# A change to a kernel

A Trainium2 kernel in Tile. Each change is traced through the code before it is run; then its result is given, and at the end why.

## The inputs

The reference program's inputs, by name, type and shape:

~~~text
x: float32 [128, 32, 256]
ctx_1024: float32 [128, 257, 256]
L0_xattn_Wq: float32 [256, 256]
L0_xattn_bq: float32 [256]
L0_xattn_Wk: float32 [256, 256]
L0_xattn_bk: float32 [256]
L0_xattn_Wv: float32 [256, 256]
L0_xattn_bv: float32 [256]
L0_attn_Wq: float32 [128, 256]
L0_attn_bq: float32 [128]
L0_attn_Wk: float32 [128, 256]
L0_attn_bk: float32 [128]
L0_attn_Wv: float32 [128, 256]
L0_attn_bv: float32 [128]
L0_attn_Wo: float32 [256, 128]
L0_attn_bo: float32 [256]
L0_ffn_w1: float32 [1024, 256]
L0_ffn_w2: float32 [256, 1024]
L1_xattn_wq: float32 [16, 16, 16]
L1_xattn_bq: float32 [16, 16]
L1_xattn_wk: float32 [16, 16, 16]
L1_xattn_bk: float32 [16, 16]
L1_xattn_wv: float32 [16, 16, 16]
L1_xattn_bv: float32 [16, 16]
L1_xattn_wo: float32 [256, 256]
L1_xattn_bo: float32 [256]
L1_attn_Wq: float32 [256, 256]
L1_attn_bq: float32 [256]
L1_attn_Wk: float32 [256, 256]
L1_attn_bk: float32 [256]
L1_attn_Wv: float32 [256, 256]
L1_attn_bv: float32 [256]
L1_ffn_router_w: float32 [8, 256]
L1_ffn_w1: float32 [8, 256, 1024]
L1_ffn_w2: float32 [8, 1024, 256]
~~~

## The kernel

This version passes the check below. Parts that the changes do not touch are left out, as marked.

~~~python
from contextlib import ExitStack
import concourse.bass as bass
import concourse.tile as tile
from concourse import mybir
from concourse._compat import with_exitstack
from concourse.masks import make_identity
F32 = mybir.dt.float32
BF16 = mybir.dt.bfloat16
I32 = mybir.dt.int32
AF = mybir.ActivationFunctionType
ALU = mybir.AluOpType
AX = mybir.AxisListType
PSUM = bass.MemoryType.PSUM
DRAM = bass.MemoryType.DRAM
P = 128
D = 256
S = 32
NB = 4
SK = 257
NKC = 2
LK = NKC * P
NH = 16
FF = 1024
E = 8
# ... lines 25 to 28 left out
MAGIC = 12582912.0
EPS = 1e-5
# ... lines 31 to 38 left out
def rounds_of_tiles(together):
    per, most, pairs = [], 0, 0
# ... lines 41 to 47 left out
class Slots:
    def __init__(self, items):
        self.free = [(0.0, i, t) for i, t in enumerate(items)]
        self.waiting = []
class Thread:
    def __init__(self, work, rank, at):
        self.work, self.rank, self.at = work, rank, at
        self.ask = None
        self.done = None
        self.waiting = []
class Order:
    LAG = {"PE": 300.0, "DVE": 130.0, "ACT": 150.0, "POOL": 90.0, "SP": 3500.0}
# ... lines 60 to 62 left out
    def __init__(self):
        self.until = dict.fromkeys(self.LAG, 0.0)
        self.idle = lambda ns: None
        self.recent = []
        self.array = 0.0
        self.ready = []
        self.table = None
        self.now = None
    def thread(self, work, rank, at=None):
        t = Thread(work, rank, self.now.at if at is None else at)
        outer, self.now = self.now, t
        self.go_on(t, None)
        self.now = outer
        return t
    def give(self, slots, item):
        at = self.now.at
        if slots.waiting:
            t = min(slots.waiting, key=lambda t: t.rank)
            slots.waiting.remove(t)
            t.at = max(t.at, at)
            outer, self.now = self.now, t
            self.go_on(t, item)
            self.now = outer
        else:
            slots.free.append((at, len(slots.free), item))
    def go_on(self, t, value):
        while True:
            try:
                ask = t.work.send(value)
            except StopIteration:
                t.done = t.at
                for w in t.waiting:
                    w.at = max(w.at, t.at)
                    outer, self.now = self.now, w
                    self.go_on(w, None)
                    self.now = outer
                return
            value = None
            if isinstance(ask, Slots):
                if not ask.free:
                    ask.waiting.append(t)
                    return
                best = min(ask.free, key=lambda f: f[:2])
                ask.free.remove(best)
                t.at = max(t.at, best[0])
# ... lines 108 to 114 stand in the diff
                t.at = max(t.at, ask.done)
            else:
                t.ask = ask
                self.ready.append(t)
                return
    def keep_busy(self, begin):
        at, since = self.until["PE"], begin - self.WINDOW
# ... lines 122 to 124 left out
        ns = self.idle(min(begin - at, self.SHARE * self.WINDOW - took))
        if ns:
            self.recent.append((at, at + ns, self.array - array))
            self.until["PE"] = at + ns
            self.filled = getattr(self, "filled", 0) + ns
    WINDOW = 3400.0
# ... lines 131 to 168 left out
def perceiver(ctx: ExitStack, tc: tile.TileContext, a: dict, out: bass.AP):
    nc = tc.nc
    n_tok = a["x"].shape[0]
    G = n_tok // P
    TOGETHER = routed_together(G)
    CAP = capacity(n_tok)
    REG = region(n_tok)
    ROUNDS = rounds_of_tiles(TOGETHER)
    NT = max(ROUNDS)
    DUMP = E * REG
    NOBODY = DUMP + P
    n_slots = NOBODY + P
    const = ctx.enter_context(tc.tile_pool(name="const", bufs=1))
    dram = ctx.enter_context(tc.tile_pool(name="dram", bufs=1, space=DRAM))
    small = ctx.enter_context(tc.tile_pool(name="small", bufs=6))
    x_rows = dram.tile([n_tok + P, D], F32, name="x_rows")
    slot_ids = dram.tile([n_slots, IDW], I32, name="slot_ids")
    def cload(name, shape, dtype=F32, eng=None):
        t = const.tile(shape, dtype, name=name)
        (eng or nc.sync).dma_start(t, a[name])
# ... lines 189 to 205 stand in the diff
    ident = const.tile([P, P], F32, name="ident")
    make_identity(nc, ident)
    identb = const.tile([P, P], BF16, name="identb")
    nc.vector.tensor_copy(identb, ident)
    ones = const.tile([P, P], F32, name="ones")
    nc.gpsimd.memset(ones, 1.0)
    mhalf = const.tile([P, 1], F32, name="mhalf")
    nc.gpsimd.memset(mhalf, -0.5)
    def keep_where(t, pattern, base, mult, fill, op=ALU.is_ge):
# ... lines 215 to 217 left out
    def blocks(t, size, fill):
        keep_where(t, [[-S, NB], [0, size]], 0, 1, fill)
        keep_where(t, [[S, NB], [0, size]], S - 1, -1, fill)
# ... lines 221 to 243 left out
    own2 = const.tile([P, 2], F32, name="own2")
    nc.vector.tensor_tensor(own2, own4[:, 0:2], own4[:, 2:4], ALU.add)
    to_own = const.tile([P, 2, 2, 2, 2, 16], F32, name="to_own")
    nc.gpsimd.memset(to_own, 0.0)
    for c in range(2):
        for i in range(2):
            for h in range(2):
                lo = (2 * c + h) * S
                nc.gpsimd.memset(to_own[lo : lo + S, i, c, i, h, :], 1.0)
    before = const.tile([P, P], F32, name="before")
# ... lines 254 to 263 left out
    logits = const.tile([P, G, E], F32, name="logits")
    counts = const.tile([P, 2, E], F32, name="counts")
    nc.vector.memset(counts, 0.0)
    done = const.tile([P, E], F32, name="done")
    nc.vector.memset(done, 0.0)
    w1q = const.tile([P, 2, FF], BF16, name="w1q")
    w2q = const.tile([P, 8, D], BF16, name="w2q")
    wscale = const.tile([P, 2], F32, name="wscale")
    fold0 = const.tile([P, 2, D], F32, name="fold0")
    fold0_b = const.tile([P, 2], F32, name="fold0_b")
    fold0_u = const.tile([P, 2], F32, name="fold0_u")
    fold0_c = const.tile([P, 1], F32, name="fold0_c")
    foldl = const.tile([P, 2, D], F32, name="foldl")
    foldl_b = const.tile([P, 2], F32, name="foldl_b")
    foldl_c = const.tile([P, 1], F32, name="foldl_c")
    fold1 = const.tile([P, 2, P], F32, name="fold1")
    fold1_b = const.tile([P, 2, 2], F32, name="fold1_b")
    fold1_u = const.tile([P, 2, 8], F32, name="fold1_u")
# ... lines 282 to 367 stand in the diff
    LANES = min(6, G)
    order = Order()
    def matmul(out, lhsT, rhs, **how):
        nc.tensor.matmul(out, lhsT=lhsT, rhs=rhs, **how)
        k, m = lhsT.shape[0], lhsT.shape[-1]
        n = 1
        for size in rhs.shape[1:]:
            n *= size
        order.array += k * m / (P * P) * n / 2.4 * (4 if rhs.dtype == F32 else 1)
    ps_s = Slots([[ps_keep.tile([P, 2 * LK], F32, name=f"sps{r}") for r in range(4)]])
    ps_g = Slots([ps_keep.tile([P, 512], F32, name=f"ps{i}") for i in range(4)])
    probs = Slots([keep.tile([P, 4 * LK], F32, name=f"probs{i}") for i in range(2)])
    tokens = Slots([keep.tile([P, D], F32, name=f"x{i}") for i in range(8)])
    halves_w = Slots([keep.tile([P, 2 * FF], F32, name=f"w{i}") for i in range(3)])
    in_turn = Slots([None])
    rows_in = Slots([keep.tile([P, D], F32, name=f"xt{i}") for i in range(3)])
    rows_mid = Slots(
# ... lines 385 to 391 left out
    class Parts:
        def __init__(self, name, n, of, size):
            self.all = keep.tile([P, of * size], F32, name=f"{name}{n}")
            self.parts = [self.all[:, i * size : (i + 1) * size] for i in range(of)]
            self.back = 0
# ... lines 397 to 434 left out
    class Lane:
        part = {
# ... lines 437 to 439 left out
        def __init__(self, i):
            self.i, self.made = i, {}
        def __call__(self, name, *shape):
            if name in self.part:
                of, lo, n = self.part[name]
                t = self(of, 2 * D)[:, lo : lo + n]
                return t if len(shape) == 1 else t.rearrange(self.dims[len(shape)], **dict(zip("abcd", shape)))
            if name not in self.made:
                self.made[name] = keep.tile([P, *shape], F32, name=f"{name}_{self.i}")
            return self.made[name]
    lanes = Slots([Lane(i) for i in range(LANES)])
    def idle(ns):
        n = int(ns // 220)
        free = [f for f in ps_s.free if f[0] <= order.until["PE"]]
        if n < 1 or not free:
            return 0.0
        f = free[0]
        for i in range(n):
            matmul(f[2][i % 4][:, 0:P], lhsT=ones, rhs=bo1[:, 0:P], start=True, stop=True)
        ps_s.free[ps_s.free.index(f)] = (order.until["PE"] + 220.0 * n, *f[1:])
        return 220.0 * n
    order.idle = idle
    def pe(ns, emit):
        return [("PE", ns, emit)]
    def dve(ns, emit):
        return [("DVE", ns, emit)]
# ... lines 466 to 469 left out
    def either(by_dve, by_pool, emit):
        return [("DVE", by_dve, lambda: emit(nc.vector)), ("POOL", by_pool, lambda: emit(nc.gpsimd))]
    def copy(out, in_, n):
        return [
            ("ACT", 60 + 0.815 * n, lambda: nc.scalar.copy(out, in_)),
            ("DVE", 67 + 1.035 * n, lambda: nc.vector.tensor_copy(out, in_)),
        ]
    def less_magic(out, in_, n):
        return [
            ("ACT", 60 + 0.845 * n, lambda: nc.scalar.activation(out, in_, AF.Copy, bias=-MAGIC)),
            ("DVE", 67 + 1.035 * n, lambda: nc.vector.tensor_scalar(out, in_, MAGIC, None, ALU.subtract)),
        ]
    def load_context(b, got):
        kT = yield from taken_from(keysT)
        yield [("SP", 450, lambda: nc.sync.dma_start(kT[0], a["ctxT"][b]), None, 0.0)]
        kn = yield from taken_from(keys)
        yield [("SP", 450, lambda: nc.sync.dma_start(kn[0], a["ctx"][b]), None, 0.0)]
        got.append((kT, kn))
    def layernorm(ln, xg):
        st, mv, rstd, xn = ln("st", 6), ln("mv", 2), ln("rstd", 1), ln("xn", D)
        def stats():
            nc.vector.bn_stats(st, xg)
            nc.vector.bn_aggr(mv, st)
        yield dve(552, stats)
        def root():
# ... lines 495 to 501 stand in the diff
        ps = yield ps_g
        pt = ps[:, 0:D].rearrange("p (c t) -> p c t", c=2)
        def turn():
            for c in range(2):
                nc.tensor.transpose(pt[:, c, :], x[:, c * P : (c + 1) * P], ident)
        yield pe(221, turn)
        yield copy(t, pt, D)
        order.give(ps_g, ps)
        return t
    def over_tokens(col, n):
        return col.unsqueeze(2).to_broadcast([P, n, P])
    def plus_columns(out, in_, col):
        def chunks():
            for c in range(2):
                nc.scalar.activation(out[:, c, :], in_[:, c, :], AF.Identity, bias=col[:, c : c + 1])
        return [
            ("ACT", 500, chunks),
            ("DVE", 335, lambda: nc.vector.tensor_tensor(out, in_, over_tokens(col, 2), ALU.add)),
# ... lines 520 to 522 left out
    def plus_row(xg, row):
        yield either(332, 740, lambda e: e.tensor_tensor(xg, xg, row, ALU.add))
    def products(out, pairs):
        for n, (lhsT, rhs) in enumerate(pairs):
            matmul(out, lhsT=lhsT, rhs=rhs, start=n == 0, stop=n == len(pairs) - 1)
    def folded_queries(xnT, ps, w):
        for oc in range(2):
            products(
                ps[:, oc * P : (oc + 1) * P],
                [(w[:, kc, oc * P : (oc + 1) * P], xnT[:, kc, :]) for kc in range(2)],
            )
    def over_keys(out, e, n, at=None):
        ps = at or (yield ps_g)
        by_key = ps[:, 0 : n * LK].rearrange("p (n c t) -> p n c t", n=n, c=NKC)
        def turn():
# ... lines 538 to 544 stand in the diff
    def cross_attention_0(g, ln, rank, loaded, kv):
        xg = ln.x
        xn = yield from layernorm(ln, xg)
        xb = order.thread(plus_row(xg, bv0), rank)
        xnT = yield from transposed(ln, xn, "xnT")
        qT, qb, nm, sums, ri = ln("qT", 2, P), ln("qb", 1), ln("nm", 1), ln("sums", 1), ln("ri", 1)
        ps = yield ps_g
        cps = ps[:, 256:257]
# ... lines 553 to 558 stand in the diff
        order.give(ps_g, ps)
        yield loaded
        sps = yield ps_g
        def scores():
            for c in range(2):
                for b in range(NB):
# ... lines 565 to 569 left out
        for kT, _ in kv[0:NB]:
            give_back(keysT, kT)
        def top():
            nc.vector.tensor_reduce(nm, sps[:, 0:SK], AX.X, ALU.max, negate=True)
            nc.vector.tensor_scalar(nm, nm, qb, qb, ALU.subtract, ALU.add)
        yield dve(645, top)
# ... lines 576 to 587 left out
        inverted = order.thread(one_step(dve(150, invert)), order.now.rank)
# ... lines 589 to 594 left out
        def average():
            for c in range(NKC):
                for b in range(NB):
# ... lines 598 to 602 left out
        order.give(probsT, pT)
        for _, kn in kv[0:NB]:
            give_back(keys, kn)
        av, last = ln("xn", D), kv[NB]
        yield dve(395, lambda: nc.vector.scalar_tensor_tensor(av, last, p_last, aps[:, 0:D], ALU.mult, ALU.add))
# ... lines 608 to 613 stand in the diff
        yield inverted
        yield dve(395, lambda: nc.vector.scalar_tensor_tensor(xg, ops[:, 0:D], ri, xg, ALU.mult, ALU.add))
        order.give(ps_g, ops)
    def masked_softmax(ln, sps, mask, scale, qb=None):
        sm, mx, nm, sums, ri = ln("sm", P), ln("mx", 1), ln("nm", 1), ln("sums", 1), ln("ri", 1)
        def top():
            nc.vector.tensor_tensor_reduce(
                out=sm, in0=sps[:, 0:P], in1=mask, scale=1.0, scalar=-3.0e38, op0=ALU.add, op1=ALU.max, accum_out=mx
            )
            if qb is None:
                nc.vector.tensor_scalar_mul(nm, mx, -scale)
            else:
                nc.vector.tensor_scalar(mx, mx, qb, None, ALU.add)
                nc.vector.scalar_tensor_tensor(nm, mx, -scale, qb, ALU.mult, ALU.add)
        yield dve(400 if qb is None else 560, top)
        order.give(ps_g, sps)
        yield act(
            400, lambda: nc.scalar.activation(sm, sm, AF.Exp, bias=nm, scale=scale, accum_out=sums), "exp"
        )
        inverted = order.thread(one_step(dve(75, lambda: nc.vector.reciprocal(ri, sums))), order.now.rank)
        ps = yield ps_g
        pT = ln("pTa", P)
        yield pe(110, lambda: nc.tensor.transpose(ps[:, 0:P], sm, ident))
        yield copy(pT, ps[:, 0:P], P)
        order.give(ps_g, ps)
        return pT, ri, inverted
# ... lines 640 to 645 stand in the diff
        ps = yield ps_g
        qkp = ps[:, 0:D].rearrange("p (c t) -> p c t", c=2)
        vps = ps[:, D : D + P]
        def project():
            for n, w in enumerate((wqa, wka)):
                products(qkp[:, n, :], [(w[:, kc, :], xnT[:, kc, :]) for kc in range(2)])
            products(vps, [(xnT[:, kc, :], wva[:, kc, :]) for kc in range(2)])
        yield pe(1335, project)
        yield plus_columns(qkT, qkp, cols[:, 12:14])
        yield dve(199, lambda: nc.vector.tensor_tensor(v[:, 0:P], vps, rows[:, 0, 0:P], ALU.add))
        order.give(ps_g, ps)
        sps = yield ps_g
        yield pe(221, lambda: products(sps[:, 0:P], [(qkT[:, 0, :], qkT[:, 1, :])]))
        pT, ri, inverted = yield from masked_softmax(ln, sps, causal, 128.0**-0.5)
        ops = yield ps_g
        yield pe(221, lambda: products(ops[:, 0:P], [(v[:, 0:P], pT)]))
        yield copy(oT, ops[:, 0:P], P)
        order.give(ps_g, ops)
        yps = yield ps_g
        yield pe(326, lambda: products(yps[:, 0:D], [(oT, woa)]))
        yield xb
        yield inverted
        yield dve(395, lambda: nc.vector.scalar_tensor_tensor(xg, yps[:, 0:D], ri, xg, ALU.mult, ALU.add))
        order.give(ps_g, yps)
    def rounded(ln, v, n):
        am, sc, worth = ln("am", 1), ln("sc", 1), ln(f"worth{n}", 1)
        def scale():
            nc.vector.tensor_reduce(am, v, AX.X, ALU.max, apply_absolute_value=True)
# ... lines 674 to 685 stand in the diff
        ps = yield ps_g
        pt = ps[:, 0:D].rearrange("p (c t) -> p c t", c=2)
        def turn():
            for c in range(2):
                nc.tensor.transpose(pt[:, c, :], xn[:, c * P : (c + 1) * P], ident)
        yield pe(221, turn)
        yield less_magic(xqT, pt, D)
        order.give(ps_g, ps)
        def half(f):
            hps = yield ps_g
            yield pe(
                440, lambda: products(hps, [(xqT[:, kc, :], w1q[:, kc, f * 512 : (f + 1) * 512]) for kc in range(2)])
            )
            yield act(
                590, lambda: nc.scalar.activation(h[:, f * 512 : (f + 1) * 512], hps, AF.Gelu, scale=worth), "gelu"
            )
            order.give(ps_g, hps)
        other = order.thread(half(1), order.now.rank)
        yield from half(0)
        yield other
        worth = yield from rounded(ln, h, 1)
        def quarter(n):
            ps = yield ps_g
            pt = ps.rearrange("p (c t) -> p c t", c=4)
            def turn():
                for c in range(4):
                    nc.tensor.transpose(pt[:, c, :], h[:, (4 * n + c) * P : (4 * n + c + 1) * P], ident)
            yield pe(388, turn)
            yield less_magic(hqT[:, 4 * n : 4 * n + 4, :], pt, 512)
            order.give(ps_g, ps)
        other = order.thread(quarter(1), order.now.rank)
# ... lines 717 to 719 left out
        yield pe(800, lambda: products(yps[:, 0:D], [(hqT[:, fc, :], w2q[:, fc, :]) for fc in range(8)]))
        order.give(ffn, buf)
        yield dve(395, lambda: nc.vector.scalar_tensor_tensor(xg, yps[:, 0:D], worth, xg, ALU.mult, ALU.add))
        order.give(ps_g, yps)
# ... lines 724 to 729 stand in the diff
        qb, last = qbl[:, 0], qbl[:, 1]
        ps = yield ps_g
        cps = ps[:, D : D + NH]
        def queries():
            for c in range(2):
                products(ps[:, c * P : (c + 1) * P], [(fold1[:, c, :], xnT[:, c, :])])
                products(cps[:, 8 * c : 8 * c + 8], [(xnT[:, c, :], fold1_u[:, c, :])])
        yield pe(888, queries)
        yield dve(85, lambda: nc.vector.tensor_tensor(qb_tok, cps, fold1_c, ALU.add))
        spread = ln("spread", 4, NB, 4)
        def moved():
            yield dve(
                137,
                lambda: nc.vector.tensor_tensor(
                    spread, qb_tok.rearrange("p (ch r) -> p ch r", ch=4).unsqueeze(2).to_broadcast([P, 4, NB, 4]),
                    own_b.unsqueeze(1).unsqueeze(3).to_broadcast([P, 4, NB, 4]), ALU.mult,
# ... lines 746 to 790 left out
        def pair(n):
# ... lines 792 to 794 left out
            for j, b in enumerate(bs):
                yield loaded[b]
                kT = kv[b][0][0]
                def scores():
                    for r in range(4):
                        for c in range(2):
                            matmul(
# ... lines 802 to 804 left out
                                start=True, stop=True, tile_position=(32 * r, 64 * c),
# ... lines 806 to 811 left out
            def top(s):
                for r in range(2 * s, 2 * s + 2):
                    nc.vector.tensor_reduce(nm[:, :, r], sps[r].rearrange("p (j k) -> p j k", j=2), AX.X, ALU.max)
                at = nm[:, :, 2 * s : 2 * s + 2]
                nc.vector.scalar_tensor_tensor(
# ... lines 817 to 823 stand in the diff
                    yield t
                if hf["avp"] is None:
                    def taken():
                        hf["avp"] = yield ps_g
                    if not hf["asked"]:
                        hf["asked"].append(order.thread(taken(), order.now.rank))
                    yield hf["asked"][0]
                avp = hf["avp"].rearrange("p (s b n) -> p s b n", s=2, b=NB)
                for j, b in enumerate(bs):
                    def products_of_keys():
                        for k in range(NKC):
                            for c in range(2):
                                for i in range(2):
                                    lo = 32 * (2 * c + i)
                                    matmul(
                                        avp[lo : lo + 32, s, b, :],
# ... lines 840 to 845 left out
            def half(s):
# ... lines 847 to 889 left out
        def over_top():
            nc.vector.tensor_tensor(nms, nms, qb, ALU.subtract)
            nc.vector.tensor_tensor(p_l, last, qb, ALU.add)
# ... lines 893 to 896 left out
        def inverse():
            nc.vector.tensor_tensor(sums, sums, by_r, ALU.add)
            nc.vector.reciprocal(ri[:, 0], sums)
# ... lines 900 to 902 left out
        rx = e[:, 0 : 4 * LK].rearrange("p (w n q) -> p w n q", w=2, q=S)
        for w in range(2):
            yield either(
                598, 1280,
                lambda e: e.tensor_tensor(
                    rx[:, w], ri[:, w].rearrange("p i s b -> p (i s b)").unsqueeze(2).to_broadcast([P, 16, S]),
                    same_q.unsqueeze(1).to_broadcast([P, 16, S]), ALU.mult,
                ),
# ... lines 911 to 929 stand in the diff
        yield dve(
            333,
            lambda: nc.vector.tensor_tensor(
                al.rearrange("p (n q) -> p n q", q=S), rps[:, D : 2 * D].rearrange("p (n q) -> p n q", q=S),
                last_v[:, g].rearrange("p s b -> p (s b)").unsqueeze(2).to_broadcast([P, 8, S]), ALU.mult,
            ),
        )
        order.give(ps_g, rps)
        yield either(332, 740, lambda e: e.tensor_tensor(aR, aR, al, ALU.add))
        ops = yield ps_g
        yield pe(757, lambda: products(ops[:, 0:D], [(aR[:, s * P : (s + 1) * P], wvo1[:, s, :]) for s in range(2)]))
        yield xb
        yield dve(335, lambda: nc.vector.tensor_tensor(xg, ops[:, 0:D], xg, ALU.add))
        order.give(ps_g, ops)
    def self_attention_1(g, ln):
# ... lines 945 to 950 stand in the diff
        yield plus_columns(qT, ps[:, 0:D].rearrange("p (c t) -> p c t", c=2), foldl_b)
        order.give(ps_g, ps)
        sps = yield ps_g
        yield pe(440, lambda: products(sps[:, 0:P], [(qT[:, oc, :], xnT[:, oc, :]) for oc in range(2)]))
        vps = yield ps_g
        yield pe(765, lambda: products(vps[:, 0 : D + 1], [(xnT[:, kc, :], wvl[:, kc, :]) for kc in range(2)]))
        def values():
            nc.vector.tensor_tensor(qb, vps[:, D : D + 1], foldl_c, ALU.add)
            nc.vector.tensor_tensor(v, vps[:, 0:D], rows[:, 2, :], ALU.add)
# ... lines 960 to 963 left out
        yield pe(326, lambda: products(ops[:, 0:D], [(pT, v)]))
        yield inverted
        yield dve(395, lambda: nc.vector.scalar_tensor_tensor(xg, ops[:, 0:D], ri, xg, ALU.mult, ALU.add))
        order.give(ps_g, ops)
    def router(g, ln):
        xg = ln.x
        sent = [order.thread(locked(at_out, "POOL", 1000, lambda: nc.gpsimd.dma_start(out[g * P : (g + 1) * P, :], xg)), order.now.rank)]
        xn = yield from layernorm(ln, xg)
# ... lines 972 to 975 left out
        ps = yield ps_g
# ... lines 977 to 992 left out
    def scatter(dst, idx, src, op=ALU.bypass):
# ... lines 994 to 1001 left out
    def route(r):
# ... lines 1003 to 1006 left out
        def made(name, *shape, dtype=F32):
# ... lines 1008 to 1048 left out
        ps = yield ps_g
        rps = ps[:, 0 : 4 * RB * E].rearrange("p (n k i e) -> p n k i e", n=2, k=2, i=RB)
# ... lines 1051 to 1056 left out
        rank = made("rank", 2, RB, E)
# ... lines 1058 to 1130 left out
    def tiles_of_round(r):
        n = ROUNDS[r]
        work, last = route_work, r == len(ROUNDS) - 1
# ... lines 1134 to 1141 left out
        over = lambda t: t.unsqueeze(1).to_broadcast(te)
        tiles = iota_t[:, 0:n].unsqueeze(2).to_broadcast(te)
        def there():
            two = work.tile([P, 2, E], F32, name="t_two")
            nc.vector.tensor_scalar_min(two, counts, float(CAP))
            nc.vector.tensor_tensor(full, two[:, 0, :], two[:, 1, :], ALU.add)
            nc.vector.tensor_scalar(full, full, 1.0 / TS, (1 if last else -1) * (TS - 1) / (2.0 * TS), ALU.mult, ALU.add)
            nc.vector.tensor_scalar(full, full, MAGIC, MAGIC, ALU.add, ALU.subtract)
            nc.vector.tensor_tensor(full, full, done, ALU.subtract)
# ... lines 1151 to 1178 left out
        order.now.made = i_row, i_exp
# ... lines 1180 to 1187 left out
    def expert_tile(r, t, i_row, i_exp):
        after = sum(TOGETHER[: r + 1]) + 0 + (t + 0) // 2
# ... lines 1190 to 1193 left out
        w1, w2 = [], []
# ... lines 1195 to 1215 left out
        mid = yield rows_mid
        ps = yield ps_g
        pt = ps[:, 0:D].rearrange("p (c t) -> p c t", c=2)
        def turn():
# ... lines 1220 to 1228 left out
        wk = w1[0].rearrange("p (kc f) -> p kc f", kc=2)
        for half in range(2):
# ... lines 1231 to 1242 left out
        order.give(halves_w, w1[0])
        yield landed[1]
        wf = w2[0].rearrange("p (fc d) -> p fc d", fc=8)
        yps = yield ps_g
        for f in range(0, 8, 2):
            def back():
                for fc in range(f, f + 2):
                    matmul(
                        yps[:, 0:D], lhsT=hT[:, fc, :], rhs=wf[:, fc, :], start=fc == 0, stop=fc == 7
                    )
            yield [("PE", 757, back, None, 400.0)]
        order.give(halves_w, w2[0])
        order.give(rows_mid, mid)
# ... lines 1256 to 1258 left out
            ("DVE", 395, lambda: nc.vector.tensor_scalar(y, yps[:, 0:D], gate, None, ALU.mult)),
            ("ACT", 372, lambda: nc.scalar.mul(y, yps[:, 0:D], gate)),
        ]
        order.give(ps_g, yps)
# ... lines 1263 to 1268 stand in the diff
        yield whole
        for b in range(NB):
            yield from load_context(g * NB + b, kv)
        order.give(whole, None)
        last = yield last_rows
        yield [("SP", 450, lambda: nc.sync.dma_start(last, a["ctx_last"][g * NB : (g + 1) * NB].unsqueeze(1).to_broadcast([NB, S, D])))]
        kv.append(last)
    def load_one(b, kv):
        yield from load_context(b, kv)
        yield order.LAG["SP"]
    def tokens_of(g, x):
        yield [("SP", 450, lambda: nc.sync.dma_start(x, a["x"][g * P : (g + 1) * P, :]))]
    def group(g):
        rank = order.now.rank
        x = yield tokens
        there = order.thread(tokens_of(g, x), rank)
# ... lines 1285 to 1292 left out
        loaded = [order.thread(load_one(g * NB + b, kv[b]), (g, 1 + b)) for b in range(NB)]
        yield from feed_forward_0(g, ln)
        yield from cross_attention_1(g, ln, rank, loaded, kv)
# ... lines 1296 to 1299 left out
    def all_groups():
        for g in range(G):
            done_groups.append(order.thread(group(g), (g, 0)))
        g = 0
        for r, n in enumerate(TOGETHER):
            g += n
            routed.append(order.thread(route_after(r, done_groups[g - n : g], routed[-1:] or [tables_set]), (g, 0)))
        return
        yield
    def route_after(r, groups, before_it):
        for t in groups + before_it:
            yield t
# ... lines 1312 to 1317 stand in the diff
    main.close()
def laid_out(i):
    import numpy as np
    f = {k: np.asarray(v) for k, v in i.items()}
    a = {}
    def in_chunks(w):
        return w.reshape(-1, P, w.shape[1]).transpose(1, 0, 2)
    n_b = f["x"].shape[0]
    a["x"] = f["x"].reshape(n_b * S, D)
    a["ctx"] = f["ctx_1024"][:, :LK].reshape(n_b, NKC, P, D).transpose(0, 2, 1, 3)
    last = a["ctx_last"] = f["ctx_1024"][:, LK]
    a["ctxT"] = f["ctx_1024"].reshape(n_b, SK, 2, P).transpose(0, 3, 2, 1)
    col = lambda n: f[n].reshape(-1, P).T
    a["cols"] = np.concatenate(
        [
            col(n)
# ... lines 1334 to 1340 left out
    rows = np.zeros((5, D), np.float32)
# ... lines 1342 to 1352 left out
    bdq, bdk = (np.zeros((P, 2, P), np.float32) for _ in range(2))
    bdb = np.zeros((P, 2, 8), np.float32)
# ... lines 1355 to 1360 left out
    bdv = np.zeros((P, 2, P), np.float32)
# ... lines 1362 to 1373 left out
    w1 = f["L1_ffn_w1"].reshape(E, 2, P, FF).transpose(0, 2, 1, 3).reshape(E * P, 2 * FF)
    w2 = f["L1_ffn_w2"].reshape(E, 8, P, D).transpose(0, 2, 1, 3).reshape(E * P, 2 * FF)
# ... lines 1376 to 1396 left out
~~~

## The check

Each version is built for the chip and then run in the instruction-level simulator with its race detector on. The run must end, and the outputs must be finite and agree with the reference within bounds. A version can fail by a data race, a semaphore race, a deadlock, NaN or inf, wrong values, a read of memory that it has not written, or a refusal by the build. The simulator fills memory that was never written with NaN and refuses most reads of bytes that still belong to an earlier tile. Tile gives a tile its slot at its first write; tiles of one tag take their slots in the order in which the code first writes them, while other ready work may be reordered; a deadlock over slots is found when the kernel is built.

## Change 1, to the kernel above

~~~diff
--- before.py
+++ after.py
@@ -108,7 +108,7 @@
                 value = best[2]
             elif isinstance(ask, float):
                 t.at += ask
-            elif isinstance(ask, Thread):
+            elif not isinstance(ask, list):
                 if ask.done is None:
                     ask.waiting.append(t)
                     return
@@ -189,17 +189,12 @@
         return t
     cols = cload("cols", [P, 14])
     rows = const.tile([P, 3, D], F32, name="rows")
-    nc.sync.dma_start(rows, a["rows"][0:3].partition_broadcast(P))
-    wv0 = cload("wv0", [P, 2, D])
-    wqa = cload("wqa", [P, 2, P])
-    wka = cload("wka", [P, 2, P])
-    wva = cload("wva", [P, 2, P])
-    woa = cload("woa", [P, D])
-    wr = cload("wr", [P, 2, E])
-    last_s = cload("last_s", [P, G, 2, NB])
-    last_v = cload("last_v", [P, G, 2, NB])
+    wv0, wva = const.tile([P, 2, D], F32, name="wv0"), const.tile([P, 2, P], F32, name="wva")
+    wqa, wka = const.tile([P, 2, P], F32, name="wqa"), const.tile([P, 2, P], F32, name="wka")
+    woa, wr = const.tile([P, D], F32, name="woa"), const.tile([P, 2, E], F32, name="wr")
+    last_s = const.tile([P, G, 2, NB], F32, name="last_s")
+    last_v = const.tile([P, G, 2, NB], F32, name="last_v")
     wvl = const.tile([P, 2, D + 1], F32, name="wvl")
-    nc.sync.dma_start(wvl[:, :, 0:D], a["wvl"])
     bv0 = const.tile([P, D], F32, name="bv0")
     nc.scalar.dma_start(bv0, a["rows"][3].partition_broadcast(P))
     nc.vector.tensor_scalar_mul(bv0, bv0, 1.0 / 16)
@@ -282,86 +277,6 @@
     fold1_c = const.tile([P, NH], F32, name="fold1_c")
     wvo1 = const.tile([P, 2, D], F32, name="wvo1")
     bo1 = const.tile([P, D], F32, name="bo1")
-    with tc.tile_pool(name="prep", bufs=1) as prep, tc.tile_pool(name="ps_p", bufs=3, space=PSUM) as ps_m:
-        def pload(name, shape):
-            t = prep.tile(shape, F32, name=name)
-            nc.scalar.dma_start(t, a[name])
-            return t
-        def over_columns(col):
-            t = prep.tile([P, 2, P], F32, name="over", tag="over", bufs=2)
-            nc.vector.tensor_copy(t, col.unsqueeze(2).to_broadcast([P, 2, P]))
-            return t
-        for wq, wk, n, fold, fold_b, fold_c, scale in (
-            ("wq0", "wk0", 0, fold0, fold0_b, fold0_c, 1.0), ("wql", "wkl", 8, foldl, foldl_b, foldl_c, 1.0 / 16),
-        ):
-            wq, wk = pload(wq, [P, 2, D]), pload(wk, [P, 2, D])
-            bq, bk = cols[:, n : n + 2], cols[:, n + 2 : n + 4]
-            for jc in range(2):
-                fps = ps_m.tile([P, D], F32, name="fps", tag="m")
-                for ec in range(2):
-                    nc.tensor.matmul(
-                        fps, lhsT=wq[:, ec, jc * P : (jc + 1) * P], rhs=wk[:, ec, :], start=ec == 0, stop=ec == 1
-                    )
-                nc.vector.tensor_scalar_mul(fold[:, jc, :], fps, scale)
-            cps = ps_m.tile([P, 5], F32, name="cps", tag="m")
-            bqs = over_columns(bq)
-            for jc in range(2):
-                for col, w, b in ((jc, wk, bq), (2 + jc, wq, bk)):
-                    for ec in range(2):
-                        nc.tensor.matmul(
-                            cps[:, col : col + 1], lhsT=w[:, ec, jc * P : (jc + 1) * P], rhs=b[:, ec : ec + 1],
-                            start=ec == 0, stop=ec == 1,
-                        )
-            for ec in range(2):
-                nc.tensor.matmul(
-                    cps[:, 4:5], lhsT=bqs[:, ec, :], rhs=bk[:, ec : ec + 1], start=ec == 0, stop=ec == 1
-                )
-            nc.vector.tensor_scalar_mul(fold_b, cps[:, 0:2], scale)
-            if n == 0:
-                nc.vector.tensor_copy(fold0_u, cps[:, 2:4])
-            else:
-                nc.vector.tensor_scalar_mul(wvl[:, :, D], cps[:, 2:4], scale)
-            nc.vector.tensor_scalar_mul(fold_c, cps[:, 4:5], scale)
-        bdq, bdk, bdb = pload("bdq", [P, 2, P]), pload("bdk", [P, 2, P]), pload("bdb", [P, 2, 8])
-        bdv, wo1 = pload("bdv", [P, 2, P]), pload("wo1", [P, 2, D])
-        bqs, bvs = over_columns(cols[:, 4:6]), over_columns(cols[:, 6:8])
-        for c in range(2):
-            fps = ps_m.tile([P, P], F32, name="fps", tag="m")
-            nc.tensor.matmul(fps, lhsT=bdq[:, c, :], rhs=bdk[:, c, :], start=True, stop=True)
-            nc.vector.tensor_scalar_mul(fold1[:, c, :], fps, 0.25)
-            cps = ps_m.tile([P, 17], F32, name="cps", tag="m")
-            nc.tensor.matmul(cps[:, 0:1], lhsT=bdk[:, c, :], rhs=cols[:, 4 + c : 5 + c], start=True, stop=True)
-            nc.tensor.matmul(cps[:, 1:9], lhsT=bdq[:, c, :], rhs=bdb[:, c, :], start=True, stop=True)
-            nc.tensor.matmul(cps[:, 9:17], lhsT=bqs[:, c, :], rhs=bdb[:, c, :], start=True, stop=True)
-            b1 = small.tile([P, 1], F32, name="b1")
-            nc.vector.tensor_scalar_mul(b1, cps[:, 0:1], 0.25)
-            nc.vector.tensor_scalar(fold1_b[:, c, :], own2, b1, None, ALU.mult)
-            nc.vector.tensor_scalar_mul(fold1_u[:, c, :], cps[:, 1:9], 0.25)
-            nc.vector.tensor_scalar_mul(fold1_c[:, 8 * c : 8 * c + 8], cps[:, 9:17], 0.25)
-            wps = ps_m.tile([P, D], F32, name="wps", tag="m")
-            nc.tensor.matmul(wps, lhsT=bdv[:, c, :], rhs=wo1[:, c, :], start=True, stop=True)
-            nc.vector.tensor_copy(wvo1[:, c, :], wps)
-        bps = ps_m.tile([P, D], F32, name="bps", tag="m")
-        for c in range(2):
-            nc.tensor.matmul(bps, lhsT=bvs[:, c, :], rhs=wo1[:, c, :], start=c == 0, stop=c == 1)
-        nc.scalar.dma_start(bo1, a["rows"][4].partition_broadcast(P))
-        nc.vector.tensor_tensor(bo1, bps, bo1, ALU.add)
-        for n, (name, shape, wq) in enumerate((("w1", [P, 2, FF], w1q), ("w2", [P, 8, D], w2q))):
-            w = prep.tile(shape, F32, name=f"{name}_raw", tag="w_raw", bufs=2)
-            nc.sync.dma_start(w, a[name])
-            wf, wqf = w.rearrange("p a b -> p (a b)"), wq.rearrange("p a b -> p (a b)")
-            part = small.tile([P, 1], F32, name="part")
-            nc.vector.tensor_reduce(part, wf, AX.X, ALU.add, apply_absolute_value=True)
-            tot = ps_m.tile([P, 1], F32, name="tot", tag="m")
-            nc.tensor.matmul(tot, lhsT=ones, rhs=part, start=True, stop=True)
-            s = wscale[:, n : n + 1]
-            nc.vector.tensor_scalar(s, tot, 1.0 / (FF * D), EPS, ALU.mult, ALU.max)
-            inv = small.tile([P, 1], F32, name="inv")
-            nc.vector.reciprocal(inv, s)
-            nc.vector.tensor_scalar(wf, wf, inv, -1.0, ALU.mult, ALU.max)
-            nc.vector.tensor_scalar(wf, wf, 1.0, MAGIC, ALU.min, ALU.add)
-            nc.vector.tensor_scalar(wqf, wf, MAGIC, None, ALU.subtract)
-            nc.vector.tensor_scalar_mul(s, s, 1.0 / 127.0)
     main = ExitStack()
     keep = main.enter_context(tc.tile_pool(name="keep", bufs=1))
     ps_keep = main.enter_context(tc.tile_pool(name="ps_keep", bufs=1, space=PSUM))
@@ -495,7 +410,7 @@
             nc.gpsimd.tensor_scalar(rstd, mv[:, 1:2], EPS, None, ALU.add)
             nc.gpsimd.tensor_tensor(rstd, rstd, mhalf, ALU.pow)
         yield pool(770, root)
-        yield either(322, 660, lambda e: e.tensor_scalar(xn, xg, mv[:, 0:1], rstd, ALU.subtract, ALU.mult))
+        yield either(326, 1250, lambda e: e.tensor_scalar(xn, xg, mv[:, 0:1], rstd, ALU.subtract, ALU.mult))
         return xn
     def transposed(ln, x, name):
         t = ln(name, 2, P)
@@ -538,7 +453,7 @@
             for i in range(n):
                 for c in range(NKC):
                     nc.tensor.transpose(by_key[:, i, c, :], e[:, i * LK + c * P : i * LK + (c + 1) * P], ident)
-        yield pe(195 * n, turn)
+        yield pe(205 * n, turn)
         yield copy(out, by_key, n * LK)
         if not at:
             order.give(ps_g, ps)
@@ -553,6 +468,7 @@
         def queries():
             folded_queries(xnT, ps, fold0)
             products(cps, [(xnT[:, kc, :], fold0_u[:, kc : kc + 1]) for kc in range(2)])
+        yield from there("fold0")
         yield pe(1253, queries)
         yield plus_columns(qT, ps[:, 0:D].rearrange("p (c t) -> p c t", c=2), fold0_b)
         yield dve(70, lambda: nc.vector.tensor_tensor(qb, cps, fold0_c, ALU.add))
@@ -608,6 +524,7 @@
         order.give(last_rows, last)
         order.give(ps_g, aps)
         aT = yield from transposed(ln, av, "xnT")
+        yield from there("wv0")
         ops = yield ps_g
         yield pe(757, lambda: products(ops[:, 0:D], [(aT[:, dc, :], wv0[:, dc, :]) for dc in range(2)]))
         yield xb
@@ -640,6 +557,7 @@
     def self_attention_0(g, ln, rank):
         xg = ln.x
         xn = yield from layernorm(ln, xg)
+        yield from there("rows", "attention")
         xb = order.thread(plus_row(xg, rows[:, 1, :]), rank)
         xnT = yield from transposed(ln, xn, "xnT")
         qkT, v, oT = ln("qT", 2, P), ln("xn", D), ln("oT", P)
@@ -674,12 +592,13 @@
             nc.vector.tensor_scalar(worth, am, EPS, wscale[:, n : n + 1], ALU.max, ALU.mult)
             nc.vector.tensor_scalar(am, am, EPS, 1.0 / 127.0, ALU.max, ALU.mult)
             nc.vector.reciprocal(sc, am)
-        yield dve(710 + v.shape[1], scale)
+        yield dve(700 + v.shape[1], scale)
         yield dve(130 + 0.53 * v.shape[1], lambda: nc.vector.tensor_scalar(v, v, sc, MAGIC, ALU.mult, ALU.add))
         return worth
     def feed_forward_0(g, ln):
         xg = ln.x
         xn = yield from layernorm(ln, xg)
+        yield from there("w1", "w2")
         worth = yield from rounded(ln, xn, 0)
         buf = yield ffn
         h, xqT, hqT = buf
@@ -724,6 +643,7 @@
     def cross_attention_1(g, ln, rank, loaded, kv):
         xg = ln.x
         xn = yield from layernorm(ln, xg)
+        yield from there("second", "last")
         xb = order.thread(plus_row(xg, bo1), rank)
         xnT = yield from transposed(ln, xn, "xnT")
         qx, qb_tok, qbl = ln("qx", 2, NB, 2, S), ln("qb_tok", NH), ln("qb1", 2, NB, 4)
@@ -817,7 +737,7 @@
                     at, at, -1.0, less_last[:, bs[0] : bs[0] + 2, 2 * s : 2 * s + 2], ALU.mult, ALU.min
                 )
             def tops(s):
-                yield dve(1270, lambda: top(s))
+                yield dve(1396, lambda: top(s))
             found = [order.thread(tops(s), order.now.rank) for s in range(2)]
             def average(s, tails, pT):
                 for t in tails:
@@ -911,19 +831,17 @@
             )
         rps = yield ps_g
         for w in range(2):
-            yield pe(
-                757,
-                lambda: products(
-                    rps[:, w * D : (w + 1) * D],
-                    [
-                        (
-                            to_own[:, i].rearrange("p a b c d -> p (a b c d)"),
-                            rx[:, w, 8 * i : 8 * i + 8].rearrange("p n q -> p (n q)"),
+            def to_averages():
+                for c in range(2):
+                    for i in range(2):
+                        lo = 32 * (2 * c + i)
+                        matmul(
+                            rps[lo : lo + 32, w * D : (w + 1) * D],
+                            lhsT=to_own[64 * c : 64 * c + 64, i, c, i].rearrange("p h w -> p (h w)"),
+                            rhs=rx[64 * c : 64 * c + 64, w, 8 * i : 8 * i + 8].rearrange("p n q -> p (n q)"),
+                            start=True, stop=True, tile_position=(64 * c, lo),
                         )
-                        for i in range(2)
-                    ],
-                ),
-            )
+            yield pe(520, to_averages)
         order.give(probs, e)
         aR, al = ln("xn", D), ln("xnT", 2, P).rearrange("p c t -> p (c t)")
         yield dve(330, lambda: nc.vector.tensor_tensor(aR, aT.rearrange("p s t -> p (s t)"), rps[:, 0:D], ALU.mult))
@@ -945,6 +863,7 @@
         xg = ln.x
         xn = yield from layernorm(ln, xg)
         xnT = yield from transposed(ln, xn, "xnT")
+        yield from there("queries")
         qT, v, qb = ln("qT", 2, P), ln("xn", D), ln("qb", 1)
         ps = yield ps_g
         yield pe(888, lambda: folded_queries(xnT, ps, foldl))
@@ -1263,6 +1182,142 @@
         yield from locked(at_out, "POOL", 1620, lambda: scatter(out, ids[:, 0:1], y, ALU.add))
         order.give(rows_out, y)
         order.give(ids_of, ids)
+    def loads(*pairs):
+        for dst, src in pairs:
+            yield [("SP", 450, lambda: nc.sync.dma_start(dst, src), None, 0.0)]
+        yield order.LAG["SP"]
+    def over_columns(t, col):
+        yield dve(290, lambda: nc.vector.tensor_copy(t, col.unsqueeze(2).to_broadcast([P, 2, P])))
+    def folded(wq, wk, over, n, fold, fold_b, fold_c, fold_u, scale):
+        bq, bk = cols[:, n : n + 2], cols[:, n + 2 : n + 4]
+        ps = yield ps_g
+        def squares():
+            for jc in range(2):
+                products(ps[:, jc * D : (jc + 1) * D], [(wq[:, ec, jc * P : (jc + 1) * P], wk[:, ec, :]) for ec in range(2)])
+        yield pe(1600, squares)
+        yield dve(590, lambda: nc.vector.tensor_scalar_mul(fold.rearrange("p a b -> p (a b)"), ps, scale))
+        order.give(ps_g, ps)
+        yield from over_columns(over, bq)
+        cps = yield ps_g
+        def columns():
+            for jc in range(2):
+                for col, w, b in ((jc, wk, bq), (2 + jc, wq, bk)):
+                    products(cps[:, col : col + 1], [(w[:, ec, jc * P : (jc + 1) * P], b[:, ec : ec + 1]) for ec in range(2)])
+            products(cps[:, 4:5], [(over[:, ec, :], bk[:, ec : ec + 1]) for ec in range(2)])
+        yield pe(2200, columns)
+        def biases():
+            nc.vector.tensor_scalar_mul(fold_b, cps[:, 0:2], scale)
+            nc.vector.tensor_scalar_mul(fold_u, cps[:, 2:4], scale)
+            nc.vector.tensor_scalar_mul(fold_c, cps[:, 4:5], scale)
+        yield dve(220, biases)
+        order.give(ps_g, cps)
+    def queries_and_keys():
+        w = yield halves_w
+        mid = yield rows_mid
+        parts = [w[:, i * 2 * D : (i + 1) * 2 * D].rearrange("p (c d) -> p c d", c=2) for i in range(4)]
+        over = mid[1][:, 0:2, :]
+        yield from loads((parts[0], a["wq0"]), (parts[1], a["wk0"]))
+        made["last_loaded"] = order.thread(loads((parts[2], a["wql"]), (parts[3], a["wkl"])), (2, 1))
+        yield from folded(parts[0], parts[1], over, 0, fold0, fold0_b, fold0_c, fold0_u, 1.0)
+        made["fold0"].end()
+        yield made["last_loaded"]
+        yield made["wvl"]
+        order.now.rank = (1, 1)
+        yield from folded(parts[2], parts[3], over, 8, foldl, foldl_b, foldl_c, wvl[:, :, D], 1.0 / 16)
+        order.give(halves_w, w)
+        order.give(rows_mid, mid)
+    def second_attention():
+        mid = yield rows_mid
+        h = mid[1].rearrange("p f t -> p (f t)")
+        part = lambda i, n, m: h[:, i * P : (i + n) * P].rearrange("p (c d) -> p c d", c=2)[:, :, 0:m]
+        bdq, bdk, bdv = part(0, 2, P), part(2, 2, P), part(4, 2, P)
+        over = part(6, 2, P)
+        wo1 = yield rows_in
+        wo2 = yield rows_in
+        wo = (wo1, wo2)
+        bdb = mid[0][:, :, 0:8]
+        yield from loads(
+            (bdq, a["bdq"]), (bdk, a["bdk"]), (bdb, a["bdb"]), (bdv, a["bdv"]), (wo1, a["wo1"][:, 0, :]), (wo2, a["wo1"][:, 1, :]),
+            (bo1, a["rows"][4].partition_broadcast(P)),
+        )
+        yield from over_columns(over, cols[:, 4:6])
+        for c in range(2):
+            ps = yield ps_g
+            def squares():
+                matmul(ps[:, 0:P], lhsT=bdq[:, c, :], rhs=bdk[:, c, :], start=True, stop=True)
+                matmul(ps[:, P : P + 1], lhsT=bdk[:, c, :], rhs=cols[:, 4 + c : 5 + c], start=True, stop=True)
+                matmul(ps[:, P + 1 : P + 9], lhsT=bdq[:, c, :], rhs=bdb[:, c, :], start=True, stop=True)
+                matmul(ps[:, P + 9 : P + 17], lhsT=over[:, c, :], rhs=bdb[:, c, :], start=True, stop=True)
+                matmul(ps[:, D : 2 * D], lhsT=bdv[:, c, :], rhs=wo[c], start=True, stop=True)
+            yield pe(1300, squares)
+            def scaled():
+                nc.vector.tensor_scalar_mul(fold1[:, c, :], ps[:, 0:P], 0.25)
+                b1 = small.tile([P, 1], F32, name="b1")
+                nc.vector.tensor_scalar_mul(b1, ps[:, P : P + 1], 0.25)
+                nc.vector.tensor_scalar(fold1_b[:, c, :], own2, b1, None, ALU.mult)
+                nc.vector.tensor_scalar_mul(fold1_u[:, c, :], ps[:, P + 1 : P + 9], 0.25)
+                nc.vector.tensor_scalar_mul(fold1_c[:, 8 * c : 8 * c + 8], ps[:, P + 9 : P + 17], 0.25)
+            yield dve(520, scaled)
+            yield copy(wvo1[:, c, :], ps[:, D : 2 * D], D)
+            order.give(ps_g, ps)
+        yield from over_columns(over, cols[:, 6:8])
+        bps = yield ps_g
+        yield pe(760, lambda: products(bps[:, 0:D], [(over[:, c, :], wo[c]) for c in range(2)]))
+        yield dve(335, lambda: nc.vector.tensor_tensor(bo1, bps[:, 0:D], bo1, ALU.add))
+        order.give(ps_g, bps)
+        for t in wo:
+            order.give(rows_in, t)
+        order.give(rows_mid, mid)
+    def ternary(n, name, wq):
+        w = yield halves_w
+        wqf = wq.rearrange("p a b -> p (a b)")
+        yield from loads((w, a[name].rearrange("p a b -> p (a b)")))
+        part, inv, s = small.tile([P, 1], F32, name=f"part{n}"), small.tile([P, 1], F32, name=f"inv{n}"), wscale[:, n : n + 1]
+        yield dve(2190, lambda: nc.vector.tensor_reduce(part, w, AX.X, ALU.add, apply_absolute_value=True))
+        ps = yield ps_g
+        yield pe(220, lambda: matmul(ps[:, 0:1], lhsT=ones, rhs=part, start=True, stop=True))
+        def bounded():
+            nc.vector.tensor_scalar(s, ps[:, 0:1], 1.0 / (FF * D), EPS, ALU.mult, ALU.max)
+            nc.vector.reciprocal(inv, s)
+            nc.vector.tensor_scalar(w, w, inv, -1.0, ALU.mult, ALU.max)
+        yield dve(1350, bounded)
+        order.give(ps_g, ps)
+        def rounded_up():
+            nc.vector.tensor_scalar(w, w, 1.0, MAGIC, ALU.min, ALU.add)
+            nc.vector.tensor_scalar_mul(s, s, 1.0 / 127.0)
+        yield dve(1210, rounded_up)
+        half = len(wqf.shape) and FF
+        for i in range(2):
+            yield less_magic(wqf[:, i * half : (i + 1) * half], w[:, i * half : (i + 1) * half], half)
+        order.give(halves_w, w)
+    class Mark:
+        def __init__(self):
+            self.done, self.waiting = None, []
+        def end(self):
+            self.done = order.now.at
+            for w in self.waiting:
+                w.at = max(w.at, self.done)
+                outer, order.now = order.now, w
+                order.go_on(w, None)
+                order.now = outer
+    made = {"fold0": Mark()}
+    def prepare():
+        made["rows"] = order.thread(loads((rows, a["rows"][0:3].partition_broadcast(P))), (0, 1))
+        made["wvl"] = order.thread(loads((wvl[:, :, 0:D], a["wvl"])), (2, 1))
+        made["queries"] = order.thread(queries_and_keys(), (-1, 0))
+        made["wv0"] = order.thread(loads((wv0, a["wv0"])), (0, 1))
+        made["attention"] = order.thread(
+            loads((wqa, a["wqa"]), (wka, a["wka"]), (wva, a["wva"]), (woa, a["woa"])), (0, 1)
+        )
+        made["w1"] = order.thread(ternary(0, "w1", w1q), (0, 1))
+        made["w2"] = order.thread(ternary(1, "w2", w2q), (0, 1))
+        made["second"] = order.thread(second_attention(), (0, 1))
+        made["last"] = order.thread(loads((last_s, a["last_s"]), (last_v, a["last_v"]), (wr, a["wr"])), (1, 1))
+        return
+        yield
+    def there(*names):
+        for n in names:
+            yield made[n]
     route_work = main.enter_context(tc.tile_pool(name="route_work", bufs=1))
     rounds_done = []
     def load(g, kv):
@@ -1312,6 +1367,7 @@
         yield from route(r)
     routed, done_groups = [], []
     with tc.manual_schedule():
+        order.thread(prepare(), (-1, 0), 0.0)
         tables_set = order.thread(set_tables(), (-1, 0), 0.0)
         order.thread(all_groups(), (-1, 0), 0.0)
         order.run()
~~~

### Trace

1. Hunks in diff order:
- `go_on`: any ask that is not Slots, float or list is now treated as something with `done` and `waiting`.
- Const tiles `rows`, `wv0`, `wqa`, `wka`, `wva`, `woa`, `wr`, `last_s`, `last_v`, `wvl` keep their allocation and lose their setup DMAs.
- The `prep` and `ps_p` block goes, and with it the setup writes of `fold0*`, `foldl*`, `fold1*`, `wvo1`, `bo1`, `w1q`, `w2q`, `wscale` and `wvl[:, :, D]`.
- Cost estimates change in `layernorm`, `over_keys`, `rounded` and `tops`.
- `yield from there(...)` is added in five stages.
- The `rps` product becomes four tiled matmuls per `w`.
- New threads: `loads`, `folded`, `queries_and_keys`, `second_attention`, `ternary`, class `Mark`, `prepare`. They use `halves_w`, `rows_mid`, `rows_in` and `ps_g`.
- `order.thread(prepare(), (-1, 0), 0.0)` comes first in the manual schedule.

2. `Mark` in `go_on`. At the call `made["fold0"].end()`, `order.now` is the running queries thread. Each waiter gets `w.at = max(w.at, self.done)` and `go_on(w, None)`, and `order.now` is restored. A later asker sees `done` set and continues. Generators ask for Slots, floats, lists, Threads or a Mark, so the wider branch takes nothing unintended among the printed asks.

3. Names. `there` is also a local in `group` and `tiles_of_round`, and `made` is a local function in `route`. Those are local bindings; the stage functions shown resolve `there` and `made` to the outer ones. `prepare` is sent before `all_groups`, and every key that `there` asks for is filled before a group begins.

4. Tiled `rps`. In the old form `to_own[:, i]` is nonzero only on rows `(2c+h)*32 .. +32` and columns `(c, i, h, :)`. Output quadrant `2c+i` therefore sums rows `64c..64c+63` with that `i`. New, c=0, i=0: lhsT is 64 rows by 32, rhs is 64 rows by 8*32=256, output partitions 0-31, position (0, 0). c=0, i=1: partitions 32-63. c=1, i=1: rows 64-127, partitions 96-127, position (64, 96). Same sums, each with `start=True, stop=True` in its own quadrant. For w=1 the columns are 256-511, still the same 2 KiB bank, and w=0 needs no further accumulation, so cleared bits do no harm. Can the two row tiles collide in one bank? The Trainium skill's PSUM page reports the measured collision per bank × quadrant and clean access in different quadrants, while quoting AWS that different row tiles must not share a bank at once. Here c=0 writes quadrants 0 and 1 and c=1 writes 2 and 3. A small risk remains from that wording.

5. Folds. `squares` in `folded` writes `ps[:, 0:256]` and `ps[:, 256:512]`, and each group's two matmuls run back to back, so a later `start` clears only bits of a finished group. The scale reads all 512 columns. `fold_u` is `fold0_u` [P, 2] or `wvl[:, :, D]` [P, 2], both matching `cps[:, 2:4]`. `yield made["wvl"]` precedes the second fold. In `second_attention`, columns 0-127, 128, 129-136, 137-144 and 256-511 are disjoint.

6. Readers of the moved constants:
- `fold0` behind the mark.
- `wv0` behind its thread.
- `rows` and the `attention` weights before `self_attention_0`.
- `w1q`, `w2q`, `wscale` behind `there("w1", "w2")`.
- `fold1*`, `wvo1`, `last_s`, `last_v` and `wr` behind `there("second", "last")`, ahead of the same group's router.
- `foldl` and `wvl` behind `there("queries")`.

7. Slots. `queries_and_keys` takes one of three `halves_w`, and each `ternary` takes one. Nobody holding one asks for a second. `second_attention` takes one `rows_mid` and two of three `rows_in`; all are given back. The size of `rows_mid` is in left-out lines. No cycle appears.

8. One reader has no `there`. The filler reads:
`matmul(f[2][i % 4][:, 0:P], lhsT=ones, rhs=bo1[:, 0:P], start=True, stop=True)`
Who writes `bo1` before it? Previously it was `nc.scalar.dma_start(bo1, ...)` followed by `nc.vector.tensor_tensor(bo1, bps, bo1, ALU.add)`, both emitted in setup. Both are removed. The only writes now are the seventh pair of `second_attention`'s `loads`, `(bo1, a["rows"][4].partition_broadcast(P))`, and the later add. `ones` is still memset in setup.

9. When is the filler first emitted? `order.idle = idle` is set before the schedule runs. `keep_busy` takes `at = until["PE"]`, which starts at 0.0, and calls `self.idle(min(begin - at, self.SHARE * self.WINDOW - took))`. With `recent` empty, `took` should be 0. `idle` needs at least 220 ns and a free `ps_s` with `f[0] <= until["PE"]`; initially 0.0 <= 0.0 holds. The first PE work is `folded`'s `squares`: two SP loads of 450 ns and then a 3500 ns lag put `begin` near 4400. The idle gap is then about 4400, bounded by SHARE × 3400. `SHARE`, lines 122-124 and the caller are left out; a share of 0.1 already gives 340 ns and n=1.

10. Could the `bo1` load be emitted before that? SP issues one load per 450 ns, so about nine or ten start before 4400. Ahead of `bo1` stand `wq0`, `wk0`, `rows`, `wv0`, four attention loads, `w1` and `w2`, all created earlier at rank (-1, 0) or (0, 1). Group 0's own `x` load has rank (0, 0), and six more loads inside `second_attention` precede it. That is at least sixteen loads before `bo1`, so it starts near 7000 or later. The filler in front of the first fold reads `bo1` first.

11. Does anything else cover `bo1`? The tile is declared just above the removed block, and the lines following the removed block open `main`, `keep` and `ps_keep`. There is no memset. Its discarded product does not help: the matmul still reads 128 columns of a tile with no prior write, which either has no slot yet or holds NaN fill. Dependencies come from earlier accesses, so a later load cannot order itself in front.

12. Weighing. The filler's read of unwritten `bo1` comes at the first PE idle gap, ahead of every other suspicion, and follows from the fixed emission order. The row-tile sharing of the `rps` bank comes much later and has disjoint quadrants. A NaN result would be only a consequence of the same read. The remaining doubt is the left-out part of `keep_busy` and its caller, which might skip the first gap. The forecast is a refusal of a read of memory never written.

Verdict before the run: it reads memory that it has not written, or goes out of bounds (chance of passing: 15 in 100).

### Result

The version read memory that it had not written, or went out of bounds.

~~~text
RuntimeError: Attempt to read data for sbuf tensor bo1_183 (id: 53) accessed memory that's uninitialized
~~~

## Trying a fix

Step 8 found this fault, and steps 9 and 10 its order: the message's uninitialized `bo1_183` is `bo1`, read by the filler in `idle`. A repair must give the filler an operand written in setup; `ones` is one, needs no further wait, and has the same [P, P] shape.

~~~diff
--- before.py
+++ after.py
@@ -371,5 +371,5 @@
         f = free[0]
         for i in range(n):
-            matmul(f[2][i % 4][:, 0:P], lhsT=ones, rhs=bo1[:, 0:P], start=True, stop=True)
+            matmul(f[2][i % 4][:, 0:P], lhsT=ones, rhs=ones, start=True, stop=True)
         ps_s.free[ps_s.free.index(f)] = (order.until["PE"] + 220.0 * n, *f[1:])
         return 220.0 * n
~~~

`ones` is filled by a memset in setup, so every filler has a written operand, and the discarded product keeps its shape and its counted array time. No tile, wait or load is added. The other moved constants stand behind `there`. What remains is a second fault hidden by the first: the tiled `rps` product, the slots of `rows_mid`, or a left-out reader. Passing is likely. Chance of passing: 82 in 100.

The patched version passed the check.

The pass bears out the cause: the filler no longer reads `bo1`. The patch cures the early read and adds no wait. It gives up no part of the change and also drops the order between fillers and later writes of `bo1`. A memset of `bo1` in setup would be another place to mend. The try's "must" is too strict: an `idle` that issues no filler until the thread in `made["second"]` is done would also keep the read behind the writes. Neither was run. The tiled `rps` hunk was not tested alone, and the patched version was not run on a chip.

## Why change 1 failed

The deciding rule is the check's own: a plain matmul's read of an operand that no earlier instruction has written is refused, even where the product is discarded. Before the change, setup wrote the operand ahead of all scheduled work. On a chip, the printed score matmuls, likely into `ps_s`, use `start=True`, which the Trainium skill's PSUM page says overwrites, so stale input likely harms nothing; not run.

The trace in hindsight. The forecast was right. Steps 8 to 10 decided it, and they hold. In step 7, "Nobody holding one asks for a second" goes further than the printed lines: it holds for the new threads, but `expert_tile` gives back two `halves_w` buffers, `w1[0]` and `w2[0]`, and the lines that take them are left out. Step 10's recount gives 10 loads, the `x` load and 6 in `second_attention`, which is at least 17 ahead; 17 × 450 is 7650 ns, consistent with "at least sixteen" and "near 7000 or later".

Steps 9 and 10 rested on the left-out value of `SHARE`, the left-out lines of `keep_busy` and the selection loop; the message names only `bo1` and not its reader, and the failing run together with the pass, where only the filler's operand differs, settles that the filler read came too early. Step 7 left the size of `rows_mid` open; no deadlock showed in the patched version's run. Step 4's doubt about two row tiles in one bank stands in the patched version too; its simulator pass does not settle it for a chip.

To carry over. When setup writes become scheduled threads, list every reader of each moved tile, including dummy warm-up matmuls issued from an idle hook, and check that each has a write emitted before it.
